# A change to a kernel

A Trainium2 kernel in Tile for eight cores. Each change is traced through the code before it is run; then its result is given, and at the end why.

## The inputs

From the reference program:

~~~python
kernel_name = 'mk_vit_tower_d1_tok_img1024_r4_007efb'
~~~

The reference program's inputs, by name, type and shape, before any split over the cores:

~~~text
x: bfloat16 [64, 3, 96, 96]
L0_tok_W: bfloat16 [256, 768]
L0_tok_b: bfloat16 [256]
L0_attn_g1: bfloat16 [256]
L0_attn_b1: bfloat16 [256]
L0_attn_Wa: bfloat16 [256, 256]
L0_attn_ba: bfloat16 [256]
L0_attn_Wb: bfloat16 [256, 256]
L0_attn_bb: bfloat16 [256]
L0_attn_Wc: bfloat16 [256, 256]
L0_attn_bc: bfloat16 [256]
L0_attn_g2: bfloat16 [256]
L0_attn_b2: bfloat16 [256]
L0_attn_W1: bfloat16 [256, 1024]
L0_attn_bm1: bfloat16 [1024]
L0_attn_W2: bfloat16 [1024, 256]
L0_attn_bm2: bfloat16 [256]
L0_ffn_w_q: bfloat16 [256, 2048]
L0_ffn_bn_gamma: bfloat16 [2048]
L0_ffn_bn_beta: bfloat16 [2048]
L0_ffn_keys: bfloat16 [8, 64, 2, 128]
L0_ffn_down_embed: bfloat16 [4096, 256]
L0_ffn_up_embed: bfloat16 [4096, 256]
~~~

## The kernel

This version passes the check below. Parts that the changes do not touch are left out, as marked.

~~~python
import numpy as np
import ml_dtypes
import concourse.bass as bass
from concourse import mybir
from concourse.masks import make_identity
F32 = mybir.dt.float32
BF16 = mybir.dt.bfloat16
I32 = mybir.dt.int32
I16 = mybir.dt.int16
F16 = mybir.dt.float16
ALU = mybir.AluOpType
ACT = mybir.ActivationFunctionType
AX = mybir.AxisListType
EPS = 1e-5
NHB = 8
PE, ACTE, DVE, POOL = (mybir.EngineType.PE, mybir.EngineType.Activation, mybir.EngineType.DVE, mybir.EngineType.Pool)
T = 288
TS = [128, 128, 32]
TO = [0, 128, 256]
NT = 3
HALF = [[0], [1, 2]]
HN = [128, 160]
HO = [0, 128]
D = 256
GROUPS = [list(range(8))]
def input_shard_spec():
    return {"x": (("core_a", "core_b", "hbm"), None, None, None)}
def _pos():
    d = D // 2
    w = np.power(np.float64(10000.0), 2.0 * np.arange(d) / d).astype(np.float32)
    w = w.astype(np.float64)
    return np.stack([np.sin(w), np.cos(w)], axis=1).reshape(-1).astype(np.float32)
def kernel(tc, ins, outs):
    nc = tc.nc
# ... lines 35 to 39 left out
    def nosync(later, earlier):
        tc.add_manual_dep(later.ins, earlier.ins.name,
                          mybir.DependencyInfo(mybir.DependencyClass.NoSync, mybir.DependencyReason.DATA), reason="order")
    with tc.sbuf_pool(name="cst", bufs=1) as cst, tc.sbuf_pool(name="wk", bufs=2) as wk, \
            tc.psum_pool(name="ps", bufs=4) as ps, tc.psum_pool(name="pacc", bufs=1) as pacc:
        marks = {}
        def bank(dtype=F32):
            return ps.tile([128, 512 if dtype == F32 else 1024], dtype, tag="b", name="b", bufs=5)
        ely = tc.sbuf_pool(name="ely", bufs=1)
        el = ely.__enter__()
        X = el.tile([48, 3, 16, 96], BF16, name="X")
        Wt = el.tile([128, 2, 768], BF16, name="Wt")
        rows3 = cst.tile([128, D], BF16, name="rows3")
        bm2r = cst.tile([128, D], BF16, name="bm2r")
        Vs = [cst.tile([128, 128], BF16, name="V%d" % i) for i in range(2)]
        Vs.append(cst.tile([32, 128], BF16, name="V2"))
        ident = cst.tile([128, 128], BF16, name="identt")
# ... lines 57 to 59 left out
        def ldx(c, eng):
            eng.dma_start(out=X[:, c].rearrange("k p w -> k (p w)"),
                          in_=x[:, c, :, :].rearrange("n (h p) w -> n h (p w)", p=16))
        wsrc = ins["L0_tok_W"][:, :].rearrange("(a e) k -> e a k", a=2)
        voff = {}
        rows = [0, 0, 0]
        def ldv(eng, nm, k, v):
            voff[nm] = (v, rows[v])
            eng.dma_start(out=Vs[v][rows[v]:rows[v] + k, :], in_=ins[nm][:].rearrange("(a b) -> a b", b=128))
            rows[v] += k
# ... lines 70 to 78 left out
        for nm in ("g1", "b1"):
            ldv(nc.scalar, "L0_attn_" + nm, 2, 0)
        nc.gpsimd.memset(Vs[1][:], 0.0)
        Wg = el.tile([128, 3, 2, D], BF16, name="Wg")
        for i, nm in enumerate(["a", "b", "c"]):
            nc.sync.dma_start(out=Wg[:, i], in_=ins["L0_attn_W" + nm][:, :].rearrange("(a p) e -> p a e", a=2))
        for nm in ("ba", "bb", "bc"):
# ... lines 86 to 89 left out
        W1 = el.tile([128, 2, 1024], BF16, name="W1")
        nc.sync.dma_start(out=W1[:], in_=ins["L0_attn_W1"][:, :].rearrange("(a p) e -> p a e", a=2))
        nc.gpsimd.dma_start(out=bm2r[0:1, :], in_=ins["L0_attn_bm2"][:].rearrange("(o d) -> o d", o=1))
        W2 = el.tile([128, 8, D], BF16, name="W2")
        nc.sync.dma_start(out=W2[:], in_=ins["L0_attn_W2"][:, :].rearrange("(a p) e -> p a e", a=8))
        Wq = el.tile([128, 2, 2048], BF16, name="Wq")
        nc.sync.dma_start(out=Wq[:], in_=ins["L0_ffn_w_q"][:, :].rearrange("(a p) e -> p a e", a=2))
        DT = cst.tile([128, 2, 4096], BF16, name="DT")
        for q in range(4):
            nc.sync.dma_start_transpose(out=DT[:, :, 1024 * q:1024 * q + 1024], in_=ins["L0_ffn_down_embed"][1024 * q:1024 * q + 1024, :])
        KT = cst.tile([128, 1024], BF16, name="KT")
# ... lines 101 to 103 left out
        UP = cst.tile([128, 32, D], BF16, name="UP")
        for q in range(2):
            nc.sync.dma_start(out=UP[:, 16 * q:16 * q + 16], in_=ins["L0_ffn_up_embed"][:, :].rearrange("(c p) d -> p c d", p=128)[:, 16 * q:16 * q + 16])
        zer = cst.tile([128, D], BF16, name="zer")
        nc.vector.memset(zer[:], 0.0)
        ones = cst.tile([128, 128], BF16, name="ones")
        nc.vector.memset(ones[:], 1.0)
        nhalf = cst.tile([128, 4], F32, name="nhalf")
        nc.vector.memset(nhalf[:], -0.5)
        accb = [pacc.tile([128, 512], F32, name="acc%d" % t, tag="acc%d" % t) for t in range(2)]
        acc = [accb[0][:, 0:D], accb[1][:, 0:D], accb[1][:, D:2 * D]]
        Xp = el.tile([48, 3, 6, 256], BF16, name="Xp")
        WtT = el.tile([128, 6, D], BF16, name="WtT")
        XT = el.tile([128, 6, 64, 6], BF16, name="XT")
        nc.vector.memset(XT[:, :, 48:64].rearrange("p k n w -> p k (n w)"), 0.0)
        def words(n, nm, step):
            w = cst.tile([128, n], F32, name=nm)
            nc.gpsimd.iota(w[:].bitcast(I32), pattern=[[0, n // 64], [step, 64]], base=0, channel_multiplier=0)
            return w
        KW = [[words(512, "kw%d%d" % (t, pp), 64 if pp == 0 else 1) for pp in range(2)] for t in range(2)]
        KW2 = [words(128, "kw2%d" % pp, 64 if pp == 0 else 1) for pp in range(2)]
        def hi(ap):
            return ap.bitcast(F16).rearrange("p (n two) -> p n two", two=2)[:, :, 1]
        def lo(ap):
            return ap.bitcast(I16).rearrange("p (n two) -> p n two", two=2)[:, :, 0]
        ident2 = cst.tile([128, 32], BF16, name="ident2")
# ... lines 130 to 133 left out
        mask4 = cst.tile([128, 4, 16], BF16, name="mask4")
# ... lines 135 to 137 left out
        iotaC = cst.tile([128, 32, 32], I16, name="iotaC")
        nc.gpsimd.iota(iotaC[:], pattern=[[1, 32], [0, 32]], base=0, channel_multiplier=0)
        iotaP = cst.tile([128, 128, 2], BF16, name="iotaP")
        nc.gpsimd.iota(iotaP[:], pattern=[[1, 128], [0, 2]], base=0, channel_multiplier=0, allow_small_or_imprecise_dtypes=True)
        hT = el.tile([128, 2, T], BF16, name="hT")
        yT = el.tile([128, 2, 384], BF16, name="yT")
        nc.gpsimd.memset(yT[:, :, T:384], 0.0)
        stt = [el.tile([128, 2, HN[hf]], BF16, name="stt%d" % hf) for hf in range(2)]
        h2T = el.tile([128, 2, T], BF16, name="h2T")
        gT = el.tile([128, 8, 384], BF16, name="gT")
        nc.gpsimd.memset(gT[:, :, T:384], 0.0)
        x4T = cst.tile([128, 2, T], BF16, name="x4T")
        hb = el.tile([128, NT, D], BF16, name="hb")
        VC = cst.tile([128, 3, 32], F32, name="VC")
        def col(nm, i):
            v, o = voff[nm]
            return VC[:, v, o + i:o + i + 1]
        def warm(cnt):
            for i in range(cnt):
                nc.tensor.matmul(wp[0][:, 0:D], lhsT=zer[:, 0:128], rhs=zer[:], start=True, stop=True, skip_group_check=True)
        def amm(t, o0, o1, lhsT, rhs, start=False, stop=False, m=128):
            return nc.tensor.matmul(acc[t][0:m, o0:o1], lhsT=lhsT, rhs=rhs, start=start, stop=stop, skip_group_check=True)
        class Norm:
            def __init__(self, name, hf, srcs):
                self.name, self.hf, self.srcs, self.ts = name, hf, srcs, HALF[hf]
                self.mv = cst.tile([128, len(self.ts), 2], F32, name="%smv%d" % (name, hf))
                self.xc = el.tile([128, len(self.ts), D], BF16, name="%sxc%d" % (name, hf))
            def bn(self, i):
                self.st = wk.tile([128, 6], F32, name="bnst", tag="bnst", bufs=3)
                nc.vector.bn_stats(self.st[:], self.srcs[self.ts[i]])
            def aggr(self, i):
                nc.vector.bn_aggr(self.mv[:, i, :], self.st[:])
            def stats(self):
                for i in range(len(self.ts)):
                    self.bn(i)
                    self.aggr(i)
            def rstd(self, eps, tag=""):
                k = len(self.ts)
                ve = cst.tile([128, k], F32, name="%sve%d%s" % (self.name, self.hf, tag))
                rs = cst.tile([128, k], F32, name="%srs%d%s" % (self.name, self.hf, tag))
                (nc.gpsimd if tag == "x" else nc.vector).tensor_scalar(ve[:], self.mv[:, :, 1], float(eps), None, ALU.add)
                marks[self.name + str(self.hf)] = nc.gpsimd.tensor_tensor(rs[:], ve[:], nhalf[:, 0:k], ALU.pow)
                return rs
            def center(self):
                for i, t in enumerate(self.ts):
                    nc.vector.tensor_scalar(self.xc[:, i], self.srcs[t], self.mv[:, i, 0:1], None, ALU.subtract)
            def diag(self, rs, tag=""):
                dg = el.tile([128, len(self.ts), 128], BF16, name="%sdg%d%s" % (self.name, self.hf, tag))
                for i in range(len(self.ts)):
                    nc.vector.tensor_scalar(dg[:, i], ident[:], rs[:, i:i + 1], None, ALU.mult)
                return dg
            def transp(self, dg, p=None):
                self.p = [bank() if p is None else p, bank()]
                for c in range(2):
                    for i, t in enumerate(self.ts):
                        o = TO[t] - HO[self.hf]
                        nc.tensor.matmul(self.p[c][:, o:o + TS[t]], lhsT=self.xc[:, i, c * 128:c * 128 + 128], rhs=dg[:, i, 0:TS[t]],
                                         start=True, stop=True, skip_group_check=True)
            def evac(self, dst, g=None, b=None):
                n = HN[self.hf]
                sl = slice(HO[self.hf], HO[self.hf] + n)
                if g is None:
                    nc.scalar.copy(dst[:, 0, sl], self.p[0][:, 0:n])
                    nc.vector.tensor_copy(dst[:, 1, sl], self.p[1][:, 0:n])
                else:
                    nc.scalar.activation(dst[:, 0, sl], self.p[0][:, 0:n], ACT.Identity, bias=col(b, 0), scale=col(g, 0))
                    nc.vector.tensor_scalar(dst[:, 1, sl], self.p[1][:, 0:n], col(g, 1), col(b, 1), ALU.mult, ALU.add)
        def biasmm(dst, nm, i, n):
            v, o = voff[nm]
            nc.tensor.matmul(dst, lhsT=Vs[v][:], rhs=ident[:, o + i:o + i + 1].broadcast_to((128, n)), start=True, stop=False, skip_group_check=True)
        GATES = [("a", ACT.Sigmoid, F32), ("b", ACT.Tanh, F32), ("c", ACT.Sigmoid, BF16)]
        gts = {}
        def gate(hf, gi):
            nm, fn, dt = GATES[gi]
            n = HN[hf]
            sl = slice(HO[hf], HO[hf] + n)
            p = bank()
            for ec in range(2):
                dst = p[:, ec * n:ec * n + n]
                biasmm(dst, "L0_attn_b" + nm, ec, n)
                for k in range(2):
                    nc.tensor.matmul(dst, lhsT=Wg[:, gi, k, ec * 128:ec * 128 + 128], rhs=hT[:, k, sl], start=False, stop=(k == 1), skip_group_check=True)
            g = gts[hf, gi] = el.tile([128, 2, n], dt, name="g%d%d" % (hf, gi))
            nc.scalar.activation(g[:].rearrange("p a b -> p (a b)"), p[:, 0:2 * n], fn)
        nus = {}
        def scan_in(hf):
            n = HN[hf]
            ga, gb = gts[hf, 0], gts[hf, 1]
            nu = nus[hf] = el.tile([128, 2, n], F32, name="nu%d" % hf)
            nc.vector.scalar_tensor_tensor(nu[:], ga[:], 1.0, gb[:], ALU.subtract, ALU.mult)
            for s0 in range(0, T, 36):
                if HO[hf] <= s0 < HO[hf] + n:
                    nc.vector.memset(ga[:, :, s0 - HO[hf]], 0.0)
        def scan(hf, ec):
            init = 0.0 if hf == 0 else stt[0][:, ec, HN[0] - 1:HN[0]]
            nc.vector.tensor_tensor_scan(stt[hf][:, ec], gts[hf, 0][:, ec], nus[hf][:, ec], init, ALU.mult, ALU.subtract)
        def scan_out(hf):
            nc.vector.tensor_tensor(yT[:, :, HO[hf]:HO[hf] + HN[hf]], gts[hf, 2][:], stt[hf][:], ALU.mult)
        def acc_x(hf, ln, dg):
            for i, t in enumerate(HALF[hf]):
                amm(t, 0, D, dg[:, i], ln.xc[:, i], start=(t < 2))
        def acc_y(hf):
            for t in HALF[hf]:
                for c in range(2):
                    amm(t, c * 128, c * 128 + 128, yT[:, c, TO[t]:TO[t] + 128], ident[:], stop=(c == 1))
        def acc_h(hf):
            for t in HALF[hf]:
                amm(t, 0, D, ident[:], hb[:, t])
                amm(t, 0, D, ones[:], bm2r[:])
        def mlp(hf, i):
            n = HN[hf]
            sl = slice(HO[hf], HO[hf] + n)
            per = 512 // n
            hs = range(i * per, min(8, i * per + per))
            p = bank()
            for hc in hs:
                dst = p[:, (hc - hs[0]) * n:(hc - hs[0]) * n + n]
                biasmm(dst, "L0_attn_bm1", hc, n)
                for k in range(2):
                    nc.tensor.matmul(dst, lhsT=W1[:, k, hc * 128:hc * 128 + 128], rhs=h2T[:, k, sl], start=False, stop=(k == 1), skip_group_check=True)
            nc.scalar.activation(gT[:, hs[0]:hs[-1] + 1, sl], p[:, 0:len(hs) * n].rearrange("p (h n) -> p h n", n=n), ACT.Gelu)
        def mlp2(hf, h0, h1):
            for hc in range(h0, h1):
                for t in HALF[hf]:
                    amm(t, 0, D, gT[:, hc, TO[t]:TO[t] + 128], W2[:, hc, :], stop=(hc == 7))
        qT = cst.tile([128, 16, T], BF16, name="qT")
        bst = cst.tile([128, 2, 16, 6], F32, name="bst")
        def q_mm(hf, i):
            n = HN[hf]
            sl = slice(HO[hf], HO[hf] + n)
            js = range(i * (512 // n), min(16, (i + 1) * (512 // n)))
            p = bank()
            for m, j in enumerate(js):
                for k in range(2):
                    nc.tensor.matmul(p[:, m * n:m * n + n], lhsT=Wq[:, k, j * 128:j * 128 + 128], rhs=x4T[:, k, sl],
                                     start=(k == 0), stop=(k == 1), skip_group_check=True)
            return hf, js, p
        def q_ev(q):
            hf, js, p = q
            n = HN[hf]
            sl = slice(HO[hf], HO[hf] + n)
            nc.scalar.copy(qT[:, js[0]:js[-1] + 1, sl], p[:, 0:len(js) * n].rearrange("p (h n) -> p h n", n=n))
        def q_bn(q, m0=0, m1=9):
            hf, js, p = q
            for j in js[m0:m1]:
                nc.vector.bn_stats(bst[:, hf, j, :], qT[:, j, HO[hf]:HO[hf] + HN[hf]])
        H = cst.tile([128, 32, T], BF16, name="H")
        DTv = DT[:].rearrange("d k (c p) -> d k c p", p=128)
        def h_mm(hf, i):
            n = HN[hf]
            sl = slice(HO[hf], HO[hf] + n)
            cs = range(i * (512 // n), min(32, (i + 1) * (512 // n)))
            p = bank()
            for m, c in enumerate(cs):
                for k in range(2):
                    nc.tensor.matmul(p[:, m * n:m * n + n], lhsT=DTv[:, k, c], rhs=x4T[:, k, sl],
                                     start=(k == 0), stop=(k == 1), skip_group_check=True)
            return hf, cs, p
        def h_ev(h):
            hf, cs, p = h
            n = HN[hf]
            sl = slice(HO[hf], HO[hf] + n)
            return nc.scalar.activation(H[:, cs[0]:cs[-1] + 1, sl], p[:, 0:len(cs) * n].rearrange("p (h n) -> p h n", n=n), ACT.Gelu_apprx_tanh)
        bv = bst[:].rearrange("p h j (two s) -> p h j two s", two=2)
        loc = cst.tile([128, 2, 16], F32, name="loc")
        Zs = cst.tile([128, 2, 16, 4], F32, name="Zs")
        def partial(hf):
            w = HN[hf] / 2.0
            me, m2 = bv[:, hf, :, :, 1], bv[:, hf, :, :, 2]
            z = Zs[:, :, :, 2 * hf:2 * hf + 2]
            tm = cst.tile([128, 16, 2], F32, name="tm%d" % hf)
            if hf == 0:
                nc.gpsimd.tensor_tensor(tm[:], me, me, ALU.mult)
                nc.gpsimd.tensor_scalar(z[:, 0], me, w, None, ALU.mult)
                nc.gpsimd.tensor_scalar(tm[:], tm[:], w, None, ALU.mult)
                nc.gpsimd.tensor_tensor(z[:, 1], tm[:], m2, ALU.add)
            else:
                nc.vector.tensor_tensor(tm[:], me, me, ALU.mult)
                nc.vector.tensor_scalar(z[:, 0], me, w, None, ALU.mult)
                nc.vector.scalar_tensor_tensor(z[:, 1], tm[:], w, m2, ALU.mult, ALU.add)
                nc.vector.tensor_reduce(loc[:], Zs[:], AX.X, ALU.add)
        hq = [(0, i) for i in range(8)] + [(1, i) for i in range(11)]
        hw = []
        def hmm(k=1):
            for _ in range(k):
                if hq:
                    hw.append(h_mm(*hq.pop(0)))
        def hev(k=1):
            for _ in range(k):
                if hw:
                    i = h_ev(hw.pop(0))
                    if "g11" in marks:
                        nosync(i, marks["g11"])
        fold = cst.tile([128, 192], BF16, name="fold")
        fold2 = cst.tile([128, 128], BF16, name="fold2")
        VC2 = VC[:, 2]
        with tc.manual_schedule(engines={PE, ACTE, DVE, POOL}):
# ... lines 335 to 360 left out
            hp0, hp1 = bank(), pacc.tile([128, 512], F32, name="warm", tag="warm")
            hsrc = [hp0[:, 0:D], hp1[:, 0:D], hp1[:, D:2 * D]]
            def tok(t):
                for kk in range(6):
                    nc.tensor.matmul(hsrc[t], lhsT=XTf[:, kk, TO[t]:TO[t] + 128], rhs=WtT[:, kk, :], start=(kk == 0 and t < 2), stop=False, skip_group_check=True)
                nc.tensor.matmul(hsrc[t], lhsT=ones[:], rhs=rows3[:], start=False, stop=True, skip_group_check=True)
            def vcols(v, k):
                p = bank(BF16)
                nc.tensor.transpose(p[:, 0:k], Vs[v][0:k], ident[0:k, 0:k])
                nc.scalar.copy(VC[:, v], p[:, 0:32])
            E2 = EPS * EPS / (1.0 + EPS)
            La, Lb = Norm("l1", 0, hsrc), Norm("l1", 1, hsrc)
            tok(0)
            La.stats()
            ra = La.rstd(E2, "e")
            nc.scalar.copy(hb[:, 0], hsrc[0])
            vcols(0, 128)
            La.center()
            o = voff["L0_attn_g1"][1]
            nc.vector.tensor_scalar(VC[:, 0, o:o + 2], VC[:, 0, o:o + 2], float((1.0 + EPS) ** -0.5), None, ALU.mult)
            tok(1)
            tok(2)
            da = La.diag(ra)
            La.transp(da)
            La.evac(hT, "L0_attn_g1", "L0_attn_b1")
            Lb.bn(0)
            Lb.aggr(0)
            Lb.bn(1)
            Lb.aggr(1)
            rb = Lb.rstd(E2, "e")
            ra2 = La.rstd(EPS, "x")
            rb2 = Lb.rstd(EPS, "x")
            warm(6)
            gate(0, 0)
            gate(0, 1)
            Lb.center()
            gate(0, 2)
            nc.scalar.copy(hb[:, 1], hsrc[1])
            nc.scalar.copy(hb[:, 2], hsrc[2])
            warm(8)
            db = Lb.diag(rb)
            Lb.transp(db)
            scan_in(0)
            warm(6)
            Lb.evac(hT, "L0_attn_g1", "L0_attn_b1")
            gate(1, 0)
            gate(1, 1)
            scan(0, 0)
            scan(0, 1)
            scan_out(0)
            da2 = La.diag(ra2, "x")
            db2 = Lb.diag(rb2, "x")
            warm(4)
            wp = [pacc.tile([128, 512], F32, name="warm", tag="warm")]
            acc_x(0, La, da2)
            acc_y(0)
            gate(1, 2)
            nc.scalar.preload_act_table(ACT.Gelu)
            Ma, Mb = Norm("l2", 0, acc), Norm("l2", 1, acc)
            scan_in(1)
            Ma.bn(0)
            scan(1, 0)
            Ma.aggr(0)
            ra = Ma.rstd(EPS)
            scan(1, 1)
            scan_out(1)
            warm(12)
            acc_x(1, Lb, db2)
            acc_y(1)
            vcols(1, 128)
            Ma.center()
            da = Ma.diag(ra)
            warm(4)
            Ma.transp(da)
            acc_h(0)
            Ma.evac(h2T, "L0_attn_g2", "L0_attn_b2")
            Mb.stats()
            rb = Mb.rstd(EPS)
            Mb.center()
            warm(4)
            mlp(0, 0)
            mlp(0, 1)
            mlp2(0, 0, 4)
            db = Mb.diag(rb)
            Mb.transp(db)
            Mb.evac(h2T, "L0_attn_g2", "L0_attn_b2")
            mlp2(0, 4, 8)
            mlp(1, 0)
            acc_h(1)
            Na, Nb = Norm("l3", 0, acc), Norm("l3", 1, acc)
            Na.stats()
            ra = Na.rstd(EPS)
            Na.center()
            da = Na.diag(ra)
            mlp(1, 1)
            Na.transp(da)
            Na.evac(x4T)
            mlp(1, 2)
            qa = []
            def qq(i):
                qa.append(q_mm(0, i))
                q_ev(qa[i])
            qq(0)
            mlp2(1, 0, 3)
            qq(1)
            nc.scalar.preload_act_table(ACT.Gelu_apprx_tanh)
            q_bn(qa[0])
            q_bn(qa[1])
            mlp2(1, 3, 6)
            for t in (1, 2):
                for hc in (6, 7):
                    amm(t, 0, D, gT[:, hc, TO[t]:TO[t] + 128], W2[:, hc, :], stop=(hc == 7))
            Nb.stats()
            rb = Nb.rstd(EPS)
            qq(2)
            qq(3)
            Nb.center()
            q_bn(qa[2], 0, 3)
            db = Nb.diag(rb)
            q_bn(qa[2], 3)
            q_bn(qa[3], 0, 3)
            hmm()
            hev()
            Nb.transp(db)
            Nb.evac(x4T)
            q_bn(qa[3], 3)
            qb = []
            for i in range(6):
                qb.append(q_mm(1, i))
                q_ev(qb[i])
                if i == 0:
                    partial(0)
                q_bn(qb[i])
                if i in (1, 3, 5):
                    hmm()
                    hev()
            partial(1)
            vcols(2, 32)
            nc.gpsimd.memset(fold[:], 0.0)
            nc.gpsimd.memset(fold2[:], 0.0)
            nc.gpsimd.tensor_tensor(fold[:, 64:128], ident[:, 0:64], ident[:, 64:128], ALU.add)
            nc.gpsimd.tensor_copy(fold2[:, 0:32], ident2[:])
            while 19 - len(hq) < NHB:
                hmm()
                hev()
            nc.scalar.preload_act_table(ACT.Sqrt)
            hmm(2)
            wp = [pacc.tile([128, 512], F32, name="warm", tag="warm")]
            warm(16)
        allst = cst.tile([128, 8, 32], F32, name="allst")
        tc.hold_ready_signals(GROUPS, marks["l31"].ins)
# ... lines 512 to 515 left out
        NTOT = 8.0 * T
        tot = cst.tile([128, 2, 16], F32, name="tot")
        nc.vector.tensor_reduce(tot[:].rearrange("p a b -> p (a b)"), allst[:].rearrange("p r f -> p f r"), AX.X, ALU.add)
        msq = cst.tile([128, 16], F32, name="msq")
        nc.vector.scalar_tensor_tensor(msq[:], tot[:, 0], -1.0 / (NTOT * NTOT), tot[:, 0], ALU.mult, ALU.mult)
        var = cst.tile([128, 16], F32, name="var")
        nc.vector.scalar_tensor_tensor(var[:], tot[:, 1], 1.0 / NTOT, msq[:], ALU.mult, ALU.add)
        nc.vector.tensor_scalar(var[:], var[:], 0.0, EPS, ALU.max, ALU.add)
        sd = cst.tile([128, 16], F32, name="sd")
        sq_i = nc.scalar.activation(sd[:], var[:], ACT.Sqrt)
        g11 = nc.scalar.preload_act_table(ACT.Gelu_apprx_tanh)
        nosync(g11, sq_i)
        marks["g11"] = g11
        rs = cst.tile([128, 16], F32, name="rsq")
        nc.vector.reciprocal(rs[:], sd[:])
        scl = cst.tile([128, 16], F32, name="scl")
        g0, b0 = voff["L0_ffn_bn_gamma"][1], voff["L0_ffn_bn_beta"][1]
        nc.vector.tensor_tensor(scl[:], rs[:], VC2[:, g0:g0 + 16], ALU.mult)
        KTs = cst.tile([128, 16, 64], BF16, name="KTs")
        KTv = KT[:].rearrange("d (h k p) -> d p h k", h=8, p=2)
        shf = cst.tile([128, 16], F32, name="shf")
        shb = cst.tile([128, 16], BF16, name="shb")
# ... lines 538 to 541 left out
        ely.__exit__(None, None, None)
        late = tc.sbuf_pool(name="late", bufs=1, reuse_waits="tile")
        lt = late.__enter__()
        def sim(dst, j, tsl, n):
            nc.tensor.matmul(dst, lhsT=qT[:, j, tsl], rhs=KTs[:, j, :], start=True, stop=False, skip_group_check=True)
            nc.tensor.matmul(dst, lhsT=shb[:, j:j + 1].broadcast_to((128, n)), rhs=KTv[:, j // 8, j % 8], start=False, stop=True, skip_group_check=True)
        def sims(t, fill=0):
            tsl = slice(TO[t], TO[t] + TS[t])
            kw = KW[t] if t < 2 else KW2
            if t < 2:
                for pp in range(2):
                    step = 4 if t == 0 else 8
                    for h0 in range(0, 8, step):
                        p = bank()
                        for h in range(h0, h0 + step):
                            sim(p[:, (h - h0) * 64:(h - h0) * 64 + 64], pp * 8 + h, tsl, 128)
                        nc.scalar.copy(hi(kw[pp][:, h0 * 64:(h0 + step) * 64]), p[:, 0:step * 64])
                    hmm(fill)
                    hev(fill)
            else:
                p = bank()
                for hg in range(4):
                    for pp in range(2):
                        for hh in range(2):
                            o = (pp * 2 + hh) * 64
                            sim(p[32 * hg:32 * hg + 32, o:o + 64], pp * 8 + hg * 2 + hh, tsl, 32)
                for pp in range(2):
                    nc.scalar.copy(hi(kw[pp][:]), p[:, pp * 128:pp * 128 + 128])
        def group(nh, name):
            g = dict(nh=nh)
            g["VV"] = wk.tile([128, 2, nh, 8], F32, name="VV" + name, bufs=1)
            g["S"] = wk.tile([128, nh * 28], F32, name="S" + name, bufs=1)
            g["R"] = wk.tile([128, nh * 8], F32, name="R" + name, bufs=1)
            g["P3"] = wk.tile([128, 3, nh * 8], BF16, name="P3" + name, bufs=1)
            g["PC"] = wk.tile([128, 2, nh * 8], I16, name="PC" + name, bufs=1)
            g["ex"] = wk.tile([128, nh, 8], F32, name="ex" + name, bufs=1)
            return g
        def best(t, g, o, pps=(0, 1)):
            kw = KW[t] if t < 2 else KW2
            for pp in pps:
                for h in range(8 if t < 2 else 2):
                    nc.vector.max(g["VV"][:, pp, o + h, :], kw[pp][:, h * 64:h * 64 + 64])
        def grid(g, eng, half):
            nh = g["nh"]
            dst = half(g["S"][:]).rearrange("p (h c) -> p h c", c=28)
            vx = half(g["VV"][:, 0].rearrange("p h k -> p (h k)")).rearrange("p (h k) -> p h k", k=8)
            vy = half(g["VV"][:, 1].rearrange("p h k -> p (h k)")).rearrange("p (h k) -> p h k", k=8)
            eng.tensor_tensor(dst[:, :, 0:16].rearrange("p h (a b) -> p h a b", a=2),
                              vx[:, :, 0:2].unsqueeze(3).broadcast_to((128, nh, 2, 8)),
                              vy[:, :, 0:8].unsqueeze(2).broadcast_to((128, nh, 2, 8)), ALU.add)
            eng.tensor_tensor(dst[:, :, 16:28].rearrange("p h (a b) -> p h a b", a=6),
                              vx[:, :, 2:8].unsqueeze(3).broadcast_to((128, nh, 6, 2)),
                              vy[:, :, 0:2].unsqueeze(2).broadcast_to((128, nh, 6, 2)), ALU.add)
        def pairs(g, eng):
            nh, R, PC, ex = g["nh"], g["R"], g["PC"], g["ex"]
            for h in range(nh):
                nc.vector.max(R[:, h * 8:h * 8 + 8], g["S"][:, h * 28:h * 28 + 28])
            Rh = hi(R[:]).rearrange("p (h k) -> p h k", k=8)
            nc.vector.tensor_scalar(PC[:, 0], lo(R[:]), 127, None, ALU.bitwise_and)
            nc.vector.tensor_scalar(PC[:, 1], lo(R[:]), 7, None, ALU.logical_shift_right)
            eng(g["P3"][:, 0:2], PC[:])
            nc.vector.tensor_tensor(ex[:], Rh, Rh[:, :, 0:1].broadcast_to((128, nh, 8)), ALU.subtract)
        def expo(g):
            nc.scalar.activation(g["ex"][:], g["ex"][:], ACT.Exp)
        def soft(g, name):
            nh, ex = g["nh"], g["ex"]
            sm = wk.tile([128, nh], F32, name="sm" + name, bufs=1)
            nc.vector.tensor_reduce(sm[:], ex[:], AX.X, ALU.add)
            nc.vector.reciprocal(sm[:], sm[:])
            nc.vector.tensor_tensor(g["P3"][:, 2].rearrange("p (h k) -> p h k", k=8), ex[:], sm[:].unsqueeze(2).broadcast_to((128, nh, 8)), ALU.mult)
        PTs = {}
        def transpose(t, P3, qs):
            npr = TS[t] // 2
            if t not in PTs:
                PTs[t] = (wk.tile([128, 3, npr], BF16, name="PT%d" % t, bufs=1), wk.tile([128, npr], I16, name="PI%d" % t, bufs=1))
            PT, PI = PTs[t]
            q0, k = qs[0], len(qs)
            if t == 2:
                Pz = wk.tile([128, k, 4, 16], BF16, name="Pz%d" % q0, bufs=1)
                nc.vector.tensor_tensor(Pz[:], (G1["PC"][:, :, 64:80] if q0 == 0 else P3[:, q0:q0 + k]).unsqueeze(2).broadcast_to((128, k, 4, 16)),
                                        mask4[:].unsqueeze(1).broadcast_to((128, k, 4, 16)), ALU.mult)
                P3 = Pz[:].rearrange("p a b c -> p a (b c)")
            else:
                P3 = P3[:, q0:q0 + k]
            p = bank()
            for g in range(2):
                for q in range(k):
                    dst = p[64 * g:64 * g + 64, q * npr:q * npr + npr]
                    if t < 2:
                        rhs = ident[:].rearrange("p (u g j) -> p g u j", g=2, j=32)[:, g]
                        dst = dst.rearrange("p (u j) -> p u j", j=32)
                    else:
                        rhs = ident2[:, 16 * g:16 * g + 16]
                    nc.tensor.matmul(dst, lhsT=P3[:, q, :], rhs=rhs, start=True, stop=True, skip_group_check=True)
            if 1 in qs:
                o = qs.index(1) * npr
                nc.scalar.copy(PI[:], p[:, o:o + npr])
            nc.scalar.copy(PT[:, q0:q0 + k].rearrange("p a b -> p (a b)"), p[:, 0:k * npr])
            return PT, PI
        GHs = [lt.tile([128, 32, TS[t]], BF16, name="GH%d" % t, tag="GH%d" % t) for t in range(NT)]
        def half_unit(t):
            return min(32, TS[t] // 2)
        B0s = {}
        later = []
        def onehotB0(t, u):
            PI = PTs[t][1]
            n = half_unit(t)
            usl = slice(u * n, u * n + n)
            B0 = B0s[t, u] = lt.tile([128, 32, 32], I16, name="B0", tag="B0", bufs=3)
            nc.gpsimd.tensor_tensor(B0[:, :, 0:n], PI[:, usl].unsqueeze(1).broadcast_to((128, 32, n)), iotaC[:, 0:32, 0:n], ALU.is_equal)
        def onehotB1(t, u):
            PT = PTs[t][0]
            n = half_unit(t)
            usl = slice(u * n, u * n + n)
            B0 = B0s.pop((t, u))
            B1 = lt.tile([128, 32, 32], BF16, name="B1", tag="B1", bufs=3)
            nc.gpsimd.tensor_tensor(B1[:, :, 0:n].bitcast(I16), B0[:, :, 0:n], PT[:, 2, usl].bitcast(I16).unsqueeze(1).broadcast_to((128, 32, n)), ALU.mult)
            return B1
        def onehotA(t, u, PP):
            PT, PI = PP
            n = half_unit(t)
            A = lt.tile([128, 16, 128, 2], BF16, name="A", tag="A", bufs=3)
            nc.vector.tensor_tensor(A[:, 0:n // 2], PT[:, 0, u * n:u * n + n].rearrange("p (a b) -> p a b", b=2).unsqueeze(2).broadcast_to((128, n // 2, 128, 2)),
                                    iotaP[:].unsqueeze(1).broadcast_to((128, n // 2, 128, 2)), ALU.is_equal)
            return A
        def build(t, u, A, B1, dve=(), late=()):
            n = half_unit(t)
            Gs = lt.tile([128, 32, 2, 32], BF16, name="Gs", tag="Gs", bufs=3)
            for v0 in range(0, n, 16):
                gps = [bank(), bank()]
                for v in range(v0, v0 + 16):
                    for g in range(2):
                        nc.tensor.matmul(gps[g][:, (v - v0) * 32:(v - v0) * 32 + 32], lhsT=A[64 * g:64 * g + 64, v // 2, :, v % 2],
                                         rhs=B1[64 * g:64 * g + 64, :, v], start=True, stop=True, skip_group_check=True)
                for g in range(2):
                    src = gps[g][:].rearrange("p (u c) -> p c u", c=32)
                    if (v0, g) in late:
                        later.append((Gs[:, :, g, v0:v0 + 16], src))
                    elif (v0, g) in dve:
                        nc.vector.tensor_copy(Gs[:, :, g, v0:v0 + 16], src)
                    else:
                        nc.scalar.copy(Gs[:, :, g, v0:v0 + 16], src)
            return Gs
        def weigh(t, u, Gs, parts=0):
            n = half_unit(t)
            def view(a):
                o = u * 64 + (TO[t] if a is H else 0)
                return a[:, :, o:o + 2 * n].rearrange("p c (g j) -> p c g j", g=2)
            for i in range(parts or n // 16):
                if parts:
                    cs, js = slice(i * 32 // parts, (i + 1) * 32 // parts), slice(0, n)
                else:
                    cs, js = slice(0, 32), slice(16 * i, 16 * i + 16)
                nc.vector.tensor_tensor(view(GHs[t])[:, cs, :, js], Gs[:, cs, :, js], view(H)[:, cs, :, js], ALU.mult)
        upb = {}
        def up(t, u, c0=0, c1=32):
            n = 2 * half_unit(t)
            k = 128 // n
            if c0 == 0:
                if (t, u) in ((1, 0), (2, 0)):
                    upb[t, u] = bank()[:, 0:D]
                else:
                    if t == 0 and u == 0:
                        upb["w"] = pacc.tile([128, 512], F32, name="warm", tag="warm")
                    upb[t, u] = upb["w"][:, 0:D] if (t, u) != (0, 1) else upb["w"][:, D:2 * D]
            ub = upb[t, u]
            for c in range(c0, c1):
                o = (c % k) * n
                nc.tensor.matmul(ub[o:o + n], lhsT=GHs[t][:, c, u * 64:u * 64 + n], rhs=UP[:, c, :],
                                 start=(c < k), stop=(c >= 32 - k), skip_group_check=True)
            if c1 == 32:
                upb[t, u] = wk.tile([128, D], BF16, name="ups", tag="ups", bufs=3)
                nc.scalar.copy(upb[t, u][:], ub)
        evs = [lt.tile([128, 8, D], BF16, name="every%d" % t, bufs=1) for t in range(NT)]
        def finish(t, u, r0, r1):
            amm(t, 0, D, fold2[:] if t == 2 else fold[:, 64 - 64 * u:192 - 64 * u], upb[t, u][:], stop=True)
            ob = wk.tile([128, D], BF16, name="ob", tag="ob", bufs=4)
            nc.scalar.copy(ob[r0:r1], acc[t][r0:r1])
            every = evs[t][r0:r1]
            recv = cc.sems[sent.pop(0)]
            cc.remote_dma_broadcast_einops(every, ob[r0:r1], remote_sem=recv, repeat="R p f -> S p R f")
            cc.wait_inc(recv, 16, acquire=[every])
            of = out[:, :, :].rearrange("n s d -> (n s) d").rearrange("(r k) d -> k r d", r=8)
            nc.sync.dma_start(out=of[TO[t] + r0:TO[t] + r1], in_=every)
        sent = [0, 1, 2, 3, 4]
        with tc.manual_schedule(engines={PE, ACTE, DVE, POOL}), \
                tc.collective(replica_groups=GROUPS, shared_outs=[e[:] for e in evs], sems=5) as cc:
            G0, G1 = group(8, "0"), group(10, "1")
            hev()
            sims(0)
            hmm()
            hev()
            sims(1)
            sims(2)
            warm(8)
            nc.scalar.preload_act_table(ACT.Exp)
            best(0, G0, 0)
            grid(G0, nc.vector, lo)
            grid(G0, nc.vector, hi)
            pairs(G0, nc.gpsimd.tensor_copy)
            expo(G0)
            transpose(0, G0["P3"][:], [0, 1])
            warm(5)
            best(1, G1, 0, [0])
            soft(G0, "0")
            PT0 = transpose(0, G0["P3"][:], [2])
            nc.scalar.preload_act_table(ACT.Gelu_apprx_tanh)
            while hq or hw:
                hmm()
                hev()
            nc.scalar.preload_act_table(ACT.Exp)
            best(1, G1, 0, [1])
            onehotB0(0, 0)
            B0a = onehotB1(0, 0)
            A0a = onehotA(0, 0, PT0)
            g0a = build(0, 0, A0a, B0a, late=[(16, 1)])
            warm(10)
            onehotB0(0, 1)
            B0b = onehotB1(0, 1)
            best(2, G1, 8)
            grid(G1, nc.vector, lo)
            grid(G1, nc.vector, hi)
            pairs(G1, nc.gpsimd.tensor_copy)
            PT2 = transpose(2, G1["P3"][:, :, 64:80], [0, 1])
            PT1 = transpose(1, G1["P3"][:, :, 0:64], [0, 1])
            warm(9)
            expo(G1)
            nc.scalar.copy(*later.pop(0))
            onehotB0(2, 0)
            onehotB0(1, 0)
            A0b = onehotA(0, 1, PT0)
            soft(G1, "1")
            g0b = build(0, 1, A0b, B0b, late=[(0, 1), (16, 0), (16, 1)])
            transpose(2, G1["P3"][:, :, 64:80], [2])
            transpose(1, G1["P3"][:, :, 0:64], [2])
            while later:
                nc.scalar.copy(*later.pop(0))
            B2 = onehotB1(2, 0)
            B1a = onehotB1(1, 0)
            weigh(0, 0, g0a)
            up(0, 0)
            A2 = onehotA(2, 0, PT2)
            weigh(0, 1, g0b)
            g2 = build(2, 0, A2, B2)
            A1a = onehotA(1, 0, PT1)
            onehotB0(1, 1)
            finish(0, 0, 0, 64)
            B1b = onehotB1(1, 1)
            up(0, 1)
            weigh(2, 0, g2)
            g1a = build(1, 0, A1a, B1a)
            A1b = onehotA(1, 1, PT1)
            up(2, 0)
            finish(0, 1, 64, 128)
            weigh(1, 0, g1a)
            g1b = build(1, 1, A1b, B1b, dve=[(16, 1)])
            finish(2, 0, 0, 32)
            up(1, 0)
            weigh(1, 1, g1b, parts=4)
            up(1, 1, 0, 16)
            finish(1, 0, 0, 64)
            up(1, 1, 16, 32)
            finish(1, 1, 64, 128)
        late.__exit__(None, None, None)
~~~

## The check

Each version is built for the chip and then run in the instruction-level simulator with its race detector on. The run must end, and the outputs must be finite and agree with the reference within bounds. A version can fail by a data race, a semaphore race, a deadlock, NaN or inf, wrong values, a read of memory that it has not written, or a refusal by the build. The simulator fills memory that was never written with NaN and refuses most reads of bytes that still belong to an earlier tile. Tile gives a tile its slot at its first write; tiles of one tag take their slots in the order in which the code first writes them, while other ready work may be reordered; a deadlock over slots is found when the kernel is built.

## Change 1, to the kernel above

~~~diff
--- before.py
+++ after.py
@@ -12,7 +12,7 @@
 ACT = mybir.ActivationFunctionType
 AX = mybir.AxisListType
 EPS = 1e-5
-NHB = 8
+NHB = 7
 PE, ACTE, DVE, POOL = (mybir.EngineType.PE, mybir.EngineType.Activation, mybir.EngineType.DVE, mybir.EngineType.Pool)
 T = 288
 TS = [128, 128, 32]
@@ -178,6 +178,13 @@
                 (nc.gpsimd if tag == "x" else nc.vector).tensor_scalar(ve[:], self.mv[:, :, 1], float(eps), None, ALU.add)
                 marks[self.name + str(self.hf)] = nc.gpsimd.tensor_tensor(rs[:], ve[:], nhalf[:, 0:k], ALU.pow)
                 return rs
+            def negmean(self):
+                self.nm = cst.tile([128, len(self.ts)], F32, name="%snm%d" % (self.name, self.hf))
+                nc.vector.tensor_scalar(self.nm[:], self.mv[:, :, 0], -1.0, None, ALU.mult)
+            def center_act(self):
+                nm = self.nm
+                for i, t in enumerate(self.ts):
+                    nc.scalar.activation(self.xc[:, i], self.srcs[t], ACT.Identity, bias=nm[:, i:i + 1], scale=1.0)
             def center(self):
                 for i, t in enumerate(self.ts):
                     nc.vector.tensor_scalar(self.xc[:, i], self.srcs[t], self.mv[:, i, 0:1], None, ALU.subtract)
@@ -395,6 +402,7 @@
             gate(0, 1)
             Lb.center()
             gate(0, 2)
+            vcols(1, 128)
             nc.scalar.copy(hb[:, 1], hsrc[1])
             nc.scalar.copy(hb[:, 2], hsrc[2])
             warm(8)
@@ -415,29 +423,28 @@
             acc_x(0, La, da2)
             acc_y(0)
             gate(1, 2)
-            nc.scalar.preload_act_table(ACT.Gelu)
             Ma, Mb = Norm("l2", 0, acc), Norm("l2", 1, acc)
             scan_in(1)
             Ma.bn(0)
-            scan(1, 0)
             Ma.aggr(0)
             ra = Ma.rstd(EPS)
+            Ma.negmean()
+            scan(1, 0)
+            Ma.center_act()
+            nc.scalar.preload_act_table(ACT.Gelu)
+            da = Ma.diag(ra)
+            warm(11)
+            Ma.transp(da)
             scan(1, 1)
             scan_out(1)
-            warm(12)
             acc_x(1, Lb, db2)
             acc_y(1)
-            vcols(1, 128)
-            Ma.center()
-            da = Ma.diag(ra)
-            warm(4)
-            Ma.transp(da)
             acc_h(0)
             Ma.evac(h2T, "L0_attn_g2", "L0_attn_b2")
+            warm(4)
             Mb.stats()
             rb = Mb.rstd(EPS)
             Mb.center()
-            warm(4)
             mlp(0, 0)
             mlp(0, 1)
             mlp2(0, 0, 4)
@@ -461,37 +468,36 @@
                 qa.append(q_mm(0, i))
                 q_ev(qa[i])
             qq(0)
-            mlp2(1, 0, 3)
-            qq(1)
             nc.scalar.preload_act_table(ACT.Gelu_apprx_tanh)
             q_bn(qa[0])
-            q_bn(qa[1])
-            mlp2(1, 3, 6)
+            mlp2(1, 0, 6)
             for t in (1, 2):
                 for hc in (6, 7):
                     amm(t, 0, D, gT[:, hc, TO[t]:TO[t] + 128], W2[:, hc, :], stop=(hc == 7))
             Nb.stats()
             rb = Nb.rstd(EPS)
+            Nb.negmean()
+            qq(1)
+            Nb.center_act()
             qq(2)
+            q_bn(qa[1])
+            db = Nb.diag(rb)
+            q_bn(qa[2], 0, 1)
+            Nb.transp(db)
+            Nb.evac(x4T)
             qq(3)
-            Nb.center()
-            q_bn(qa[2], 0, 3)
-            db = Nb.diag(rb)
-            q_bn(qa[2], 3)
-            q_bn(qa[3], 0, 3)
             hmm()
             hev()
-            Nb.transp(db)
-            Nb.evac(x4T)
-            q_bn(qa[3], 3)
+            q_bn(qa[2], 1)
             qb = []
             for i in range(6):
                 qb.append(q_mm(1, i))
                 q_ev(qb[i])
                 if i == 0:
+                    q_bn(qa[3])
                     partial(0)
                 q_bn(qb[i])
-                if i in (1, 3, 5):
+                if i in (2, 4):
                     hmm()
                     hev()
             partial(1)
@@ -576,10 +582,13 @@
             g["PC"] = wk.tile([128, 2, nh * 8], I16, name="PC" + name, bufs=1)
             g["ex"] = wk.tile([128, nh, 8], F32, name="ex" + name, bufs=1)
             return g
-        def best(t, g, o, pps=(0, 1)):
+        def best(t, g, o, pps=(0, 1), between=()):
             kw = KW[t] if t < 2 else KW2
+            between = list(between)
             for pp in pps:
                 for h in range(8 if t < 2 else 2):
+                    if between and h >= 3:
+                        between.pop(0)()
                     nc.vector.max(g["VV"][:, pp, o + h, :], kw[pp][:, h * 64:h * 64 + 64])
         def grid(g, eng, half):
             nh = g["nh"]
@@ -606,9 +615,10 @@
         def soft(g, name):
             nh, ex = g["nh"], g["ex"]
             sm = wk.tile([128, nh], F32, name="sm" + name, bufs=1)
-            nc.vector.tensor_reduce(sm[:], ex[:], AX.X, ALU.add)
-            nc.vector.reciprocal(sm[:], sm[:])
-            nc.vector.tensor_tensor(g["P3"][:, 2].rearrange("p (h k) -> p h k", k=8), ex[:], sm[:].unsqueeze(2).broadcast_to((128, nh, 8)), ALU.mult)
+            return [lambda: nc.vector.tensor_reduce(sm[:], ex[:], AX.X, ALU.add),
+                    lambda: nc.vector.reciprocal(sm[:], sm[:]),
+                    lambda: nc.vector.tensor_tensor(g["P3"][:, 2].rearrange("p (h k) -> p h k", k=8), ex[:],
+                                                    sm[:].unsqueeze(2).broadcast_to((128, nh, 8)), ALU.mult)]
         PTs = {}
         def transpose(t, P3, qs):
             npr = TS[t] // 2
@@ -633,6 +643,9 @@
                     else:
                         rhs = ident2[:, 16 * g:16 * g + 16]
                     nc.tensor.matmul(dst, lhsT=P3[:, q, :], rhs=rhs, start=True, stop=True, skip_group_check=True)
+            if t == 0 and qs == [2]:
+                nc.vector.tensor_copy(PT[:, 2], p[:, 0:npr])
+                return PT, PI
             if 1 in qs:
                 o = qs.index(1) * npr
                 nc.scalar.copy(PI[:], p[:, o:o + npr])
@@ -657,12 +670,15 @@
             B1 = lt.tile([128, 32, 32], BF16, name="B1", tag="B1", bufs=3)
             nc.gpsimd.tensor_tensor(B1[:, :, 0:n].bitcast(I16), B0[:, :, 0:n], PT[:, 2, usl].bitcast(I16).unsqueeze(1).broadcast_to((128, 32, n)), ALU.mult)
             return B1
-        def onehotA(t, u, PP):
+        def onehotA(t, u, PP, A=None, v0=0, v1=None):
             PT, PI = PP
             n = half_unit(t)
-            A = lt.tile([128, 16, 128, 2], BF16, name="A", tag="A", bufs=3)
-            nc.vector.tensor_tensor(A[:, 0:n // 2], PT[:, 0, u * n:u * n + n].rearrange("p (a b) -> p a b", b=2).unsqueeze(2).broadcast_to((128, n // 2, 128, 2)),
-                                    iotaP[:].unsqueeze(1).broadcast_to((128, n // 2, 128, 2)), ALU.is_equal)
+            v1 = v1 or n
+            if A is None:
+                A = lt.tile([128, 16, 128, 2], BF16, name="A", tag="A", bufs=3)
+            k = (v1 - v0) // 2
+            nc.vector.tensor_tensor(A[:, v0 // 2:v1 // 2], PT[:, 0, u * n + v0:u * n + v1].rearrange("p (a b) -> p a b", b=2).unsqueeze(2).broadcast_to((128, k, 128, 2)),
+                                    iotaP[:].unsqueeze(1).broadcast_to((128, k, 128, 2)), ALU.is_equal)
             return A
         def build(t, u, A, B1, dve=(), late=()):
             n = half_unit(t)
@@ -705,11 +721,16 @@
                         upb["w"] = pacc.tile([128, 512], F32, name="warm", tag="warm")
                     upb[t, u] = upb["w"][:, 0:D] if (t, u) != (0, 1) else upb["w"][:, D:2 * D]
             ub = upb[t, u]
+            ce = 28 if (t, u) == (1, 1) else 32
             for c in range(c0, c1):
                 o = (c % k) * n
-                nc.tensor.matmul(ub[o:o + n], lhsT=GHs[t][:, c, u * 64:u * 64 + n], rhs=UP[:, c, :],
-                                 start=(c < k), stop=(c >= 32 - k), skip_group_check=True)
-            if c1 == 32:
+                if c >= ce:
+                    nc.tensor.matmul(acc[t][u * n:u * n + n], lhsT=GHs[t][:, c, u * 64:u * 64 + n], rhs=UP[:, c, :],
+                                     start=False, stop=True, skip_group_check=True)
+                else:
+                    nc.tensor.matmul(ub[o:o + n], lhsT=GHs[t][:, c, u * 64:u * 64 + n], rhs=UP[:, c, :],
+                                     start=(c < k), stop=(c >= ce - k), skip_group_check=True)
+            if c1 == ce:
                 upb[t, u] = wk.tile([128, D], BF16, name="ups", tag="ups", bufs=3)
                 nc.scalar.copy(upb[t, u][:], ub)
         evs = [lt.tile([128, 8, D], BF16, name="every%d" % t, bufs=1) for t in range(NT)]
@@ -727,9 +748,7 @@
         with tc.manual_schedule(engines={PE, ACTE, DVE, POOL}), \
                 tc.collective(replica_groups=GROUPS, shared_outs=[e[:] for e in evs], sems=5) as cc:
             G0, G1 = group(8, "0"), group(10, "1")
-            hev()
             sims(0)
-            hmm()
             hev()
             sims(1)
             sims(2)
@@ -742,64 +761,65 @@
             expo(G0)
             transpose(0, G0["P3"][:], [0, 1])
             warm(5)
-            best(1, G1, 0, [0])
-            soft(G0, "0")
-            PT0 = transpose(0, G0["P3"][:], [2])
             nc.scalar.preload_act_table(ACT.Gelu_apprx_tanh)
-            while hq or hw:
+            best(1, G1, 0, [0], soft(G0, "0"))
+            best(1, G1, 0, [1], [lambda: transpose(0, G0["P3"][:], [2])])
+            PT0 = PTs[0]
+            hev(9)
+            while len(hq) > 3:
                 hmm()
                 hev()
-            nc.scalar.preload_act_table(ACT.Exp)
-            best(1, G1, 0, [1])
             onehotB0(0, 0)
             B0a = onehotB1(0, 0)
             A0a = onehotA(0, 0, PT0)
-            g0a = build(0, 0, A0a, B0a, late=[(16, 1)])
-            warm(10)
+            g0a = build(0, 0, A0a, B0a)
             onehotB0(0, 1)
             B0b = onehotB1(0, 1)
             best(2, G1, 8)
             grid(G1, nc.vector, lo)
             grid(G1, nc.vector, hi)
             pairs(G1, nc.gpsimd.tensor_copy)
+            while hq or hw:
+                hmm()
+                hev()
             PT2 = transpose(2, G1["P3"][:, :, 64:80], [0, 1])
             PT1 = transpose(1, G1["P3"][:, :, 0:64], [0, 1])
-            warm(9)
+            nc.scalar.preload_act_table(ACT.Exp)
             expo(G1)
-            nc.scalar.copy(*later.pop(0))
             onehotB0(2, 0)
             onehotB0(1, 0)
+            onehotB0(1, 1)
             A0b = onehotA(0, 1, PT0)
-            soft(G1, "1")
-            g0b = build(0, 1, A0b, B0b, late=[(0, 1), (16, 0), (16, 1)])
+            warm(9)
+            g0b = build(0, 1, A0b, B0b)
+            weigh(0, 0, g0a, parts=4)
+            up(0, 0)
+            for f in soft(G1, "1"):
+                f()
             transpose(2, G1["P3"][:, :, 64:80], [2])
             transpose(1, G1["P3"][:, :, 0:64], [2])
-            while later:
-                nc.scalar.copy(*later.pop(0))
             B2 = onehotB1(2, 0)
             B1a = onehotB1(1, 0)
-            weigh(0, 0, g0a)
-            up(0, 0)
+            B1b = onehotB1(1, 1)
             A2 = onehotA(2, 0, PT2)
-            weigh(0, 1, g0b)
             g2 = build(2, 0, A2, B2)
+            finish(0, 0, 0, 64)
+            weigh(0, 1, g0b, parts=4)
+            up(0, 1)
             A1a = onehotA(1, 0, PT1)
-            onehotB0(1, 1)
-            finish(0, 0, 0, 64)
-            B1b = onehotB1(1, 1)
-            up(0, 1)
             weigh(2, 0, g2)
+            up(2, 0)
             g1a = build(1, 0, A1a, B1a)
+            finish(0, 1, 64, 128)
             A1b = onehotA(1, 1, PT1)
-            up(2, 0)
-            finish(0, 1, 64, 128)
+            g1b = build(1, 1, A1b, B1b)
             weigh(1, 0, g1a)
-            g1b = build(1, 1, A1b, B1b, dve=[(16, 1)])
             finish(2, 0, 0, 32)
             up(1, 0)
             weigh(1, 1, g1b, parts=4)
             up(1, 1, 0, 16)
             finish(1, 0, 0, 64)
-            up(1, 1, 16, 32)
+            up(1, 1, 16, 28)
+            up(1, 1, 28, 32)
             finish(1, 1, 64, 128)
         late.__exit__(None, None, None)
~~~

### Trace

1. The hunks in diff order.
- `NHB` goes from 8 to 7, which sets how many H groups are evicted before the statistics exchange.
- `Norm` gains `negmean` (new cst tile `nm`, [128,k] F32) and `center_act` (ScalarE writes `xc` from PSUM).
- `vcols(1, 128)` moves before the `hb` copies: one "b" bank, and `VC[:,1]`.
- The l2 half-0 norm moves ahead of `scan(1,1)`, and the Gelu preload moves after `center_act`.
- The q/l3 part is reordered: `Nb.center_act`, `q_bn` pieces, and hmm at i in (2,4).
- `best` takes `between`; `soft` returns closures; `transpose(0,..,[2])` evacuates on VectorE.
- `onehotA` gains A, v0 and v1.
- `up` gains `ce`, with chunks 28..31 of (1,1) going into `acc[1]`.
- The final block is reordered: tags B0, B1, A, Gs, "b", "warm".

2. `nm` is written by `nc.vector.tensor_scalar(self.nm[:], self.mv[:, :, 0], -1.0, ...)`. For Ma k=1, for Nb k=2, and the names `l2nm0` and `l3nm1` are distinct. Both `negmean()` calls follow the stats and precede `center_act`. The operation is Identity(1.0*in + (-mean)), with a [128,1] F32 bias and a PSUM source; the Trainium skill's ScalarE page defines ACTIVATE as func(scale*in+bias). The operands are legal and the result equals the old subtraction. The growth is a few bytes per partition.

3. Does `Ma.center_act` read the right `acc[0]`? The order is acc_x(0), acc_y(0), Ma.bn, aggr, rstd, negmean, center_act, diag, transp, and only then acc_h(0). The later write stays behind the read. `Ma.transp` takes two "b" banks, held until `Ma.evac`; between them only acc_x(1), acc_y(1) and acc_h(0) run on PE, none of which takes a bank. Two of five are live.

4. `vcols(1,128)` early: does `Ma.evac` still find g2/b2? `VC[:,1]` is now filled sooner, from `Vs[1]`, whose loads come in the load section. The bank is written and copied out in adjacent code lines. `warm(11)` uses `wp` set just before `acc_x(0, La, da2)`, so the "warm" slot is current. Closed.

5. Activation tables. gate(1,2) uses Sigmoid before the Gelu preload, and Identity between them is filler present in every set. mlp(1,2), the last Gelu, precedes qq(0) and the Gelu_apprx_tanh preload. The first `hev` comes later. Order is consistent.

6. Are all bn records there for `partial(0)`? Half 0 has js of 4 for i=0..3. `q_bn(qa[0])` and `q_bn(qa[1])` cover 0..7; `q_bn(qa[2],0,1)` gives 8 and `q_bn(qa[2],1)` gives 9..11; `q_bn(qa[3])` gives 12..15 immediately before `partial(0)`. Complete. The Nb stats follow mlp2(1,0,6) plus hc 6,7 for t=1,2, so `acc` is complete, and nothing writes `acc[1]` or `acc[2]` before center_act.

7. H queue count. One pop after qq(3), two at i=2 and 4: 3 popped and evicted. `while 19 - len(hq) < NHB` runs at 3,4,5,6, giving 7. `hmm(2)` makes 9 with two pending, as many as before (10 minus 8). In the last block sims(0) runs with two pending banks plus one or more of its own; each is copied out before the next in code order. `hev()` leaves one pending through sims(1), sims(2) and transpose [0,1]; `hev(9)` drains it, as `if hw` guards the loop. `len(hq)` is 10, so seven pairs run down to 3, and the final `while hq or hw` takes the last three: (1,8), (1,9), (1,10), c=24..31. All H is written before `weigh(0, 0, ...)`. The Gelu_apprx_tanh table is active at each of these, with Exp loaded before `expo(G1)`.

8. Closures. `best(1, G1, 0, [0], soft(G0, "0"))` pops at h=3,4,5: reduce, reciprocal, multiply. All three run. The second call pops the transpose at h=3, so `P3[:,2]` is already written. `PT0 = PTs[0]` exists from the [0,1] call. The new `nc.vector.tensor_copy(PT[:, 2], p[:, 0:npr])` is [128,64] F32 PSUM to BF16 SBUF; VectorE may read PSUM, and returning early skips only the copies for other q. `soft(G1,"1")` is called in a loop after `expo(G1)`. Closed.

9. Slots in the reordered block, in code order. B0: (0,0) and (0,1) are consumed by their `onehotB1`; then (2,0), (1,0), (1,1) are live together, three of three, each consumed later without another B0 in between. B1: B0a and B0b are read by builds before B2, B1a, B1b are written; three of three. A: at most A1a and A1b or a pair like it. Gs: g0a/g0b, then g0b/g2, then g1a/g1b; never above two or three. Each engine's order agrees with code order, which has a free slot at every first write, so no cycle arises over slots.

10. PSUM "b" in the block: each build takes two banks and copies them at once, the `late` list now being empty. `up(2,0)` and `up(1,0)` each open and close one bank. `warm(9)` comes before `up(0, 0)` first writes the new "warm" tile, and no `warm` follows, so no use of a displaced `wp` occurs.

11. `up(1,1)`. n=64, k=2. `up(1,1,0,16)`: c=0 and 1 start, in partitions 0:64 and 64:128. c=16..27 continues, with c=26,27 stop. `c1 == ce` is 28==28, so `ups` is written once. Then `up(1,1,28,32)`: c0 is not 0; `ub` now names the SBUF tile, but is it used as a matmul target? Every c is at least 28, so only `acc[t][u * n:u * n + n]` is written, rows 64:128. The final `c1 == ce` is 32==28, false. Closed.

12. Does `start=False` add there? The Trainium skill's PSUM page says the bit is set per quadrant and column by any matmul write and cleared by a start in the same bank and quadrant. The last start in `accb[1]` is acc_x for t=1, before the adds; columns 0:256 are set on all rows. The four adds are tokens 64..127 of tile 1 over DFF chunks 28..31, and the `fold` matmul in `finish(1,1)` adds the other 28. The sum is complete.

13. Is there a collision? `finish(1,0)` copies `acc[1][0:64]` on ScalarE while PE next writes rows 64:128 of that bank. These are different quadrants, which the PSUM page states do not collide, and Tile orders same-bank accesses in one tensor anyway. `fold[:,64:192]` has zero columns 64..127, so `finish(1,0)` leaves rows 64..127 unchanged. `acc[2]`, in the same bank, was copied out by `finish(2,0)` earlier, in code order.

14. `weigh` with parts=4 for (0,0) and (0,1): cs of 8 chunks, js 0:32, n=32; 4*8=32 chunks are covered and GH columns u*64..u*64+63 are all written before `up`. The finish order (0,0), (0,1), (2,0), (1,0), (1,1) still matches `sent`. `ups` and `ob` keep one allocation per finish. The first `finish` follows all one-hot work on GpSimd, so no wait there can hold up its inputs.

15. Weighing: no fault was found. The riskiest new access is the non-starting matmul into `acc[1][64:128]`, closed by acc_x's single start and by `ce` limiting the `ub` path. The left-out lines touch neither as far as the printed code shows. The forecast is a pass.

Verdict before the run: it passes the check (chance of passing: 90 in 100).

### Result

The version passed the check.

## Why change 1 passed

A near version deadlocked:

~~~text
concourse.bass_interp.DeadlockException: Deadlock detected!
Tile b_1209 (needed by I-1210, InstMatmult from kernel.py::641) is waiting for a slot of tag 'b' (without tag= or offset=, a tile's tag is its name) of pool 'ps' (bufs=5); all of that tag's slots are held by b_1040, b_1188, b_1195, b_1202, b_919.
If the tiles on a line above must be live at the same time, raise bufs= for their tag or give some of them another tag.
Core 0, ins I-1211, InstMatmult from kernel.py::641 deadlocked waiting for instruction I-1210, InstMatmult from kernel.py::641 to start in instruction I-1211
[cut]
~~~

From that version to this one (the hunks that bear on the fault; 7 others are left out):

~~~diff
--- before.py
+++ after.py
@@ -640,4 +644,7 @@
                         rhs = ident2[:, 16 * g:16 * g + 16]
                     nc.tensor.matmul(dst, lhsT=P3[:, q, :], rhs=rhs, start=True, stop=True, skip_group_check=True)
+            if t == 0 and qs == [2]:
+                nc.vector.tensor_copy(PT[:, 2], p[:, 0:npr])
+                return PT, PI
             if 1 in qs:
                 o = qs.index(1) * npr
@@ -735,5 +750,4 @@
             G0, G1 = group(8, "0"), group(10, "1")
             sims(0)
-            hmm()
             hev()
             sims(1)
@@ -749,18 +763,15 @@
             warm(5)
             nc.scalar.preload_act_table(ACT.Gelu_apprx_tanh)
-            best(1, G1, 0, [0])
-            soft(G0, "0")
-            hmm(3)
-            PT0 = transpose(0, G0["P3"][:], [2])
-            while hq or hw:
+            best(1, G1, 0, [0], soft(G0, "0"))
+            best(1, G1, 0, [1], [lambda: transpose(0, G0["P3"][:], [2])])
+            PT0 = PTs[0]
+            hev(9)
+            while len(hq) > 3:
                 hmm()
                 hev()
-            nc.scalar.preload_act_table(ACT.Exp)
-            best(1, G1, 0, [1])
             onehotB0(0, 0)
             B0a = onehotB1(0, 0)
             A0a = onehotA(0, 0, PT0)
-            g0a = build(0, 0, A0a, B0a, late=[(16, 1)])
-            warm(10)
+            g0a = build(0, 0, A0a, B0a)
             onehotB0(0, 1)
             B0b = onehotB1(0, 1)
~~~

The place most easily broken is the five "b" slots of pool `ps` around `transpose(0, G0["P3"][:], [2])`. An H bank taken by `hmm()` stays held until its `hev()`.

In the near version, `hmm(2)` leaves two banks pending. After `sims(0)`, `hmm()` and `hev()` keep it at two, and `hmm(3)` makes five. The transpose then asks for a sixth. The message says this: b_1209, for the matmul of `transpose`, waits while b_919, b_1040, b_1188, b_1195 and b_1202 hold every slot. The last three, seven apart, likely are the `hmm(3)` banks.

The evictions that would free a slot stand in the later `while hq or hw`. They run on ScalarE, behind the ScalarE copy of that transpose, under `manual_schedule`. That closes the cycle.

The passing version drops the `hmm()` after `sims(0)`, so `hev()` leaves one pending, and it drops `hmm(3)`. The transpose holds a second slot. `hev(9)` then drains the pending bank, and each later `hmm()` is followed by `hev()`. Moving the copy to `nc.vector.tensor_copy(PT[:, 2], p[:, 0:npr])` also takes it off the ScalarE queue; that this alone would suffice is not run. The kernel before the change had one bank pending there as well. The rule, a slot is granted only when free, comes from the message.

On a chip. No chip run of this version is shown, and a pass in the simulator leaves that open.

The trace in hindsight. The forecast was right, and step 7 decided it: two banks pending, one after `hev()`, drained by `hev(9)`, with ten groups left and the last three being c=24..31. Step 8 misstates the early return in `transpose`: with `qs` equal to `[2]` it skips the ScalarE copy of `PT[:, 2]` itself, which the VectorE copy replaces, and no copy for another q. Two side counts are inexact. Step 9 gives a loose bound, "at most A1a and A1b or a pair like it": in code order only one A tile is live, since `g1a` is built before `onehotA(1, 1, PT1)`. Step 10, "each build takes two banks": a build with n=32 takes four, two at a time; only (2,0) takes two. Both stay within the slots. The result supports steps 11 to 13 on the non-starting adds into `acc[1]` in the simulator. Step 4 rests on left-out lines for the loading of `Vs[1]`.

To carry over. When a change issues matmul groups ahead of their evictions, count the pending banks at each later first write of the same tag, and check whether the freeing copy stands behind that writer's own evacuation on a manually ordered engine.
